# A change to a kernel

A Trainium2 kernel in raw Bass. Each change is traced through the code before it is run; then its result is given, and at the end why.

## The reference

~~~python
import numpy as np
import jax
import jax.numpy as jnp
def _softmax(x, axis=-1):
    return jax.nn.softmax(x, axis=axis)
def _gelu(x):
    return jax.nn.gelu(x, approximate=True)
def _silu(x):
    return jax.nn.silu(x)
def _sigmoid(x):
    return jax.nn.sigmoid(x)
def _layernorm(x, axis=-1, eps=1e-05):
    m = jnp.mean(x, axis=axis, keepdims=True)
    v = jnp.var(x, axis=axis, keepdims=True)
    return (x - m) / jnp.sqrt(v + eps)
def _scatter_add(tgt, idx, src, axis=0):
    return tgt.at[idx].add(src)
def _segment_sum(src, seg, n):
    return jax.ops.segment_sum(src, seg, n)
kernel_name = 'mk_gnn_resnorm_d2_gnn_r16_c739b2'
def setup_inputs(seed: int=0):
    np.random.seed(seed)
    _w = jnp.asarray
    def _rec_inputs():
        import jax
        import jax.numpy as jnp
        _gk = jax.random.key(seed)
        x = -0.0006008 + 1.001 * jax.random.normal(jax.random.fold_in(_gk, 1), (6250, 256), jnp.float32)
        src = jax.random.randint(jax.random.fold_in(_gk, 2), (100000,), 0, 6250, jnp.int32)
        dst = jnp.minimum((6250 * jax.random.uniform(jax.random.fold_in(_gk, 3), (100000,)) ** 2.0).astype(jnp.int32), 99999)
        _o = jnp.argsort(dst, stable=True)
        src = src[_o]
        dst = dst[_o]
        edge_attr_64 = 0.000312547 + 1.00004 * jax.random.normal(jax.random.fold_in(_gk, 11), (100000, 64), jnp.float32)
        return (x, src, dst, edge_attr_64)
    x, src, dst, edge_attr_64 = _rec_inputs()
    def _L0_gnn_setup():
        import jax, jax.numpy as jnp
        import numpy as np
        N, E, H, DE = (625, 15625, 256, 64)
        EPS = 1e-05
        def _lin_init(k, fan_in, shape):
            s = 1.0 / np.sqrt(fan_in)
            return jax.random.uniform(k, shape, jnp.float32, -s, s)
        key = jax.random.key(seed)
        ks = jax.random.split(key, 12)
        x = jax.random.normal(ks[0], (N, H), jnp.float32)
        edge_index = jax.random.randint(ks[1], (2, E), 0, N)
        edge_attr = jax.random.normal(ks[2], (E, DE), jnp.float32)
        d_in = H + DE
        W1 = _lin_init(ks[3], d_in, (d_in, H))
        b1 = _lin_init(ks[4], d_in, (H,))
        W2 = _lin_init(ks[5], H, (H, H))
        b2 = _lin_init(ks[6], H, (H,))
        Wg = _lin_init(ks[7], d_in, (d_in, H))
        bg = _lin_init(ks[8], d_in, (H,))
        gamma = jnp.ones((H,), jnp.float32)
        beta = jnp.zeros((H,), jnp.float32)
        return {'x': x, 'edge_index': edge_index, 'edge_attr': edge_attr, 'W1': W1, 'b1': b1, 'W2': W2, 'b2': b2, 'Wg': Wg, 'bg': bg, 'gamma': gamma, 'beta': beta}
    _L0_gnn_all = _L0_gnn_setup()
    _L0_gnn_in = {k: v for k, v in _L0_gnn_all.items() if k in ('W1', 'b1', 'W2', 'b2', 'Wg', 'bg', 'gamma', 'beta')}
    del _L0_gnn_all
    def _L1_gnn_setup():
        import jax, jax.numpy as jnp
        import numpy as np
        N_NODES = 3125
        N_EDGES = 50000
        N_FEAT = 256
        N_CLASSES = 256
        K_HOPS = 2
        key = jax.random.key(seed)
        k1, k2, k3 = jax.random.split(key, 3)
        x = jax.random.normal(k1, (N_NODES, N_FEAT), dtype=jnp.float32)
        edge_index = jax.random.randint(k2, (2, N_EDGES), 0, N_NODES, dtype=jnp.int32)
        W = jax.random.normal(k3, (N_CLASSES, N_FEAT), dtype=jnp.float32) * 0.05
        b = jnp.zeros((N_CLASSES,), dtype=jnp.float32)
        return {'x': x, 'edge_index': edge_index, 'W': W, 'b': b}
    _L1_gnn_all = _L1_gnn_setup()
    _L1_gnn_in = {k: v for k, v in _L1_gnn_all.items() if k in ('W', 'b')}
    del _L1_gnn_all
    return {'x': x, 'src': src, 'dst': dst, 'edge_attr_64': edge_attr_64, 'L0_gnn_W1': _L0_gnn_in['W1'], 'L0_gnn_b1': _L0_gnn_in['b1'], 'L0_gnn_W2': _L0_gnn_in['W2'], 'L0_gnn_b2': _L0_gnn_in['b2'], 'L0_gnn_Wg': _L0_gnn_in['Wg'], 'L0_gnn_bg': _L0_gnn_in['bg'], 'L0_gnn_gamma': _L0_gnn_in['gamma'], 'L0_gnn_beta': _L0_gnn_in['beta'], 'L1_gnn_W': _L1_gnn_in['W'], 'L1_gnn_b': _L1_gnn_in['b']}
def reference(x, src, dst, edge_attr_64, L0_gnn_W1, L0_gnn_b1, L0_gnn_W2, L0_gnn_b2, L0_gnn_Wg, L0_gnn_bg, L0_gnn_gamma, L0_gnn_beta, L1_gnn_W, L1_gnn_b):
    import jax
    import jax.numpy as jnp
    def _L0_gnn_ref(x, edge_index, edge_attr, W1, b1, W2, b2, Wg, bg, gamma, beta):
        import jax, jax.numpy as jnp
        import numpy as np
        N, E, H, DE = (625, 15625, 256, 64)
        EPS = 1e-05
        def _lin_init(k, fan_in, shape):
            s = 1.0 / np.sqrt(fan_in)
            return jax.random.uniform(k, shape, jnp.float32, -s, s)
        src, dst = (edge_index[0], edge_index[1])
        ei = jnp.concatenate([x[src], edge_attr], axis=-1)
        core = jnp.maximum(ei @ W1 + b1, 0.0) @ W2 + b2
        gate = jax.nn.sigmoid(ei @ Wg + bg)
        msg = gate * core
        agg = jax.ops.segment_sum(msg, dst, num_segments=x.shape[0])
        out = agg + x
        mu = jnp.mean(out, axis=-1, keepdims=True)
        var = jnp.var(out, axis=-1, keepdims=True)
        out = (out - mu) * jax.lax.rsqrt(var + EPS) * gamma + beta
        return out
    def _L1_gnn_ref(x, edge_index, W, b):
        import jax, jax.numpy as jnp
        import numpy as np
        N_NODES = 3125
        N_EDGES = 50000
        N_FEAT = 256
        N_CLASSES = 256
        K_HOPS = 2
        n = x.shape[0]
        loop = jnp.arange(n, dtype=edge_index.dtype)
        row = jnp.concatenate([edge_index[0], loop])
        col = jnp.concatenate([edge_index[1], loop])
        deg = jax.ops.segment_sum(jnp.ones_like(col, dtype=x.dtype), col, num_segments=n)
        dinv = jnp.where(deg > 0, jax.lax.rsqrt(deg), jnp.zeros_like(deg))
        norm = dinv[row] * dinv[col]
        def hop(h, _):
            msg = h[row] * norm[:, None]
            h_new = jax.ops.segment_sum(msg, col, num_segments=n)
            return (h_new, None)
        h, _ = jax.lax.scan(hop, x, None, length=K_HOPS)
        logits = h @ W.T + b
        return jax.nn.log_softmax(logits, axis=1)
    edge_index = jnp.stack([src, dst])
    x = _layernorm(x + _L0_gnn_ref(x, edge_index, edge_attr_64, L0_gnn_W1, L0_gnn_b1, L0_gnn_W2, L0_gnn_b2, L0_gnn_Wg, L0_gnn_bg, L0_gnn_gamma, L0_gnn_beta), axis=-1)
    x = _layernorm(x + _L1_gnn_ref(x, edge_index, L1_gnn_W, L1_gnn_b), axis=-1)
    return x
_drawn_inputs = setup_inputs
def setup_inputs(seed=0):
    import zlib
    import numpy as np
    out = dict(_drawn_inputs(seed))
    spreads = {'L0_gnn_gamma': (1.0, 0.2), 'L0_gnn_beta': (0.0, 0.1), 'L1_gnn_b': (0.0, 0.1)}
    factors = {'L0_gnn_bg': 8.0}
    for name, (base, spread) in spreads.items():
        noise = np.random.default_rng([zlib.crc32(name.encode()), seed]).standard_normal(out[name].shape)
        drawn = base * np.exp(spread * noise) if base else spread * noise
        out[name] = jnp.asarray(drawn.astype(out[name].dtype))
    for name, factor in factors.items():
        out[name] = (out[name] * factor).astype(out[name].dtype)
    return out
~~~

## The kernel

This version passes the check below. Parts that the changes do not touch are left out, as marked.

~~~python
import math
from contextlib import ExitStack
import numpy as np
import concourse.bass as bass
import concourse.mybir as mybir
P = 128
GROUP = 512
TILES = 4
STEP = 2 * TILES
HOP_SLOTS = 4
HOT_TURNS = 4
HOP_STEP = HOP_SLOTS * TILES
# ... lines 13 to 46 left out
class Dense:
# ... lines 48 to 102 left out
    def banks_of(self, e):
        wide = self.unit(e)[2] * self.per_block > 512
        return [2 * (e % 2), 2 * (e % 2) + 1] if wide else [e % 4]
# ... lines 106 to 133 left out
def gnn_kernel(nc, x, src, dst, edge_attr, W1, b1, W2, b2, Wg, bg, gamma, beta, Wl, bl, out):
    N, H = x.shape
    E, DE = edge_attr.shape
    KC = H // P
    H2 = 2 * H
    NG = -(-E // GROUP)
    R = NG // 2
    HR = NG // HOP_SLOTS
    NT = NG * TILES
    OVERLAP = NG * GROUP - E
# ... lines 144 to 147 left out
    HP = H + 2
    assert KC * P == H and 2 * DE == P and NG % HOP_SLOTS == 0 and R <= P and OVERLAP < GROUP
# ... lines 150 to 158 left out
    SPARSE = NG - DENSE
# ... lines 160 to 170 left out
    with ExitStack() as ctx:
# ... lines 172 to 182 left out
        EDGE_AT = 50176
# ... lines 184 to 189 left out
        ea = at("ea", EDGE_AT + 12288, [P, 2, TILES, DE])
# ... lines 191 to 198 left out
        msg_lo = at("msg_lo", 83456, [P, STEP, H], F32R)
        msg_hi = at("msg_hi", 91712, [P, STEP, HP], F32R)
# ... lines 201 to 230 left out
        codes_at = [CODES_AT + CODE_ROOM * n for n in range(CODES)]
        codes = [at(f"codes{n}", where, [P, NB * WIDEST], F16) for n, where in enumerate(codes_at)]
        low_hot = [at(f"low_hot{n}", where + 1568, [P, P], F16) for n, where in enumerate(codes_at)]
        carry = at("carry", 115072, [P, 2, CARRIES, NB], F16)
        assert 4 * CARRIES * NB <= 117120 - 115072
        code_base = at("code_base", 112800, [P, NE])
        code_base_i = code_base.bitcast(I32)
        assert 2 * NB * WIDEST <= 1568 and 256 + 1568 <= CODE_ROOM and CODES_AT + CODES * CODE_ROOM <= 112800
        assert 99904 + 5 * ROW <= 112800 and 112800 + 4 * NE <= 115072
        hot = at("hot", 120064, [P, STEP, P])
        hot_window = at("hot_window", 120064, [P, STEP, P], F32R)
        hot_half = at("hot_half", 120064, [P, HOT_TURNS * TILES, P], F16)
        dst_t = at("dst_t", 124160, [P, NT])
        strips = at("strips", 119168, [P, STRIPS, NB], F16)
        carry_c = at("carry_c", 117120, [P, NE - SHARED])
        assert 117120 + 4 * (NE - SHARED) <= 119168 and NE <= ND
        gamma_all = at("gamma_all", 115072, [P, H])
        beta_all = at("beta_all", 116096, [P, H])
        far_rows = at("far_rows", 115072, [P, TILES, H])
        ident = sb("ident", [P, P])
        ones = sb("ones", [P, P])
        iota = sb("iota", [P, P])
        wide = sb("wide", [P, NB * WIDEST], F16)
        place_i = sb("place_i", [P, 1], I32)
        place = sb("place", [P, 1])
        place_f = sb("place_f", [P, 1])
        block_starts = sb("block_starts", [P, NB])
        pair = 2 * GROUP
        x3 = x3_room.rearrange("p (t n) -> p t n", n=H)
        assert 9 * pair <= (NB - 1) * H
        def rows_at(k, dt):
            return x3_room[:, k * pair:(k + 1) * pair].bitcast(dt).rearrange("p (s e) -> p s e", s=2)
        index_rows = x3_room[:, 0:3 * pair].rearrange("p (k s e) -> p k s e", k=3, s=2)
        dst_rows, src_rows, lo_i = (rows_at(k, I32) for k in range(3, 6))
        setup_room = x3_room[:, 6 * pair:9 * pair]
        iota_i = setup_room[:, 0:P].bitcast(I32)
        block_i = setup_room[:, P:P + NB].bitcast(I32)
        tile_min, tile_top, tile_span = (setup_room[:, 256 + 8 * k:264 + 8 * k] for k in range(3))
        base_f, top_f, span_f = (setup_room[:, 280 + 2 * k:282 + 2 * k] for k in range(3))
        span_max = setup_room[:, 286:287]
        widest, outside, agrees, low_chunk = (setup_room[0:1, 288 + k:289 + k] for k in range(4))
        least_base, too_low = setup_room[0:1, 292:294], setup_room[0:1, 296:296 + 2 * (NC - 1)]
        min_rows, span_rows = (setup_room[:, 512 * k:512 * k + 8 * DR].rearrange("p (j r) -> p j r", j=8)
                               for k in range(1, 3))
# ... lines 275 to 285 left out
        first_row = sb("first_row", [P, NG])
        next_row = sb("next_row", [P, NG])
# ... lines 288 to 310 left out
        msg = room[:, 0:STEP * H].rearrange("p (u n) -> p u n", u=STEP)
# ... lines 312 to 316 left out
        gate_product gate_seeded gate_ready core_seeded core_done msg_ready msg_upper msg_split0 msg_split1 hot_ready scattered agg_added
        slow_hot slow_scattered slow_added
        node_work node_rows node_scaled dinv_squared counts_cleared w_l_stored final_loaded
# ... lines 320 to 324 left out
        S = {n: sem(n) for n in names}
# ... lines 326 to 346 left out
        def over_groups(engine, step, first, last):
# ... lines 348 to 352 left out
            for g in range(NG - 6, last):
                step(g // 2, g % 2)
        def msg_of(table, s, half):
            return table[:, TILES * s + 2 * half:TILES * s + 2 * half + 2, 0:H]
        def at_group(stage, i, s, lag):
            turn, slot = i + (s + lag) // 2, (s + lag) % 2
            if not isinstance(turn, int) or 0 <= 2 * turn + slot < NG:
                stage(turn, slot, 2 * turn + slot)
# ... lines 361 to 394 left out
        complete = [2 * math.ceil((math.ceil(E * math.sqrt(P * CHUNK * (c + 1) / N) / GROUP) + MARGIN) / 2)
                    for c in range(NC - 1)] + [NG]
# ... lines 397 to 410 left out
        assert all(g % 2 == 0 for g in upper_at) and stored_at[-1] <= NG - 4 and begins[NC - 2] + CHUNK < NG
# ... lines 412 to 452 left out
        def at_tile(stage, half):
            n = tile_in(half)
            if n is not None:
                stage(n)
        def at_chunk(stage, half, lag, first=0):
            for q in range(NC):
                if half == max(last_halves[CHUNK * (q + 1) - 1] + lag, first if q == NC - 2 else 0):
                    stage(q)
# ... lines 461 to 489 left out
            return banks[:, of[0]:of[0] + 2, 0:width // 2 * NB].rearrange("p h (w b) -> p b h w", b=NB)
        def in_blocks_of(e, first, width):
            rows = counts[:, :, ds(first, width)]
            return rows if len(plan.banks_of(e)) == 1 else rows.rearrange("p b (h w) -> p b h w", h=2)
        def added(e):
            return min(e, SHARED)
        @block.sync
        def _(sp):
            def load_rows(to, of):
                sp.dma_start(to, of).then_inc(S["rows_loaded"], 16)
            def load_x(c):
                for rows, parts_of, tiles in chunk_pieces(c):
                    sp.dma_start(agg[parts_of, tiles, 0:H], by_block(x, rows)).then_inc(S[f"x_loaded{c}"], 16)
            pairs = 2 * GROUP
            main, full = EDGE_ROWS * pairs, (R - 1) * pairs
            for rows, index in ((dst_rows, dst), (src_rows, src)):
                load_rows(rows[0:EDGE_ROWS, :, :], index[0:main].rearrange("(r s e) -> r s e", s=2, e=GROUP))
                load_rows(rows[EDGE_ROWS:R - 1, :, :], index[main:full].rearrange("(r s e) -> r s e", s=2, e=GROUP))
                load_rows(rows[R - 1:R, 0, :], index[full:full + GROUP].rearrange("(r e) -> r e", r=1))
                load_rows(rows[R - 1:R, 1, :], index[E - GROUP:E].rearrange("(r e) -> r e", r=1))
            for c in range(NC - 1):
                load_x(c)
            sp.wait_ge(S["agg_cleared"], 1)
            load_x(NC - 1)
            sp.wait_ge(S["w_copied"], 1)
            sp.dma_start(w_l_saved, w_l_store).then_inc(S["w_l_stored"], 16)
            sp.wait_ge(S["fits_known"], 1)
            sp.wait_ge(S["agg_cleared"], 2)
            for c in range(NC):
                for rows, parts_of, tiles in chunk_pieces(c):
                    sp.dma_start(x3[parts_of, tiles, :], by_block(x, rows)).then_inc(S[f"x3_moved{c}"], 16)
            def load_ea(i, s):
                g = 2 * i + s
                wait_count(sp, S["ea_split"], g - 1)
                if isinstance(g, int):
                    e0 = min(GROUP * g, E - GROUP)
                    rows = edge_attr[e0:e0 + GROUP, :]
                else:
                    rows = edge_attr[ds(GROUP * g, GROUP), :]
                sp.dma_start(ea[:, s, :, :], rows.rearrange("(p j) d -> p j d", j=TILES)).then_inc(
                    S[f"ea_loaded{s}"], 16)
            def store_parts(k, c):
                sp.wait_ge(S[f"h{k}_part_ready"], parts_until(k, c))
                for rows, parts_of, tiles in chunk_pieces(c):
                    sp.dma_start(by_block(hop_table[k], rows), parts[parts_of, tiles, :]).then_inc(S[f"hop_stored{k}"], 16)
            def keep_x3(c):
                sp.wait_ge(S["node_rows"], rows_until(c))
                if c == NC - 1:
                    sp.wait_ge(S["node_work"], NODE_END - OWN_ROWS)
                sp.dma_start(by_block(x3_saved, whole_rows(c)), x3[:, CHUNK * c:CHUNK * (c + 1), :]).then_inc(
                    S[f"x3_moved{c}"], 16)
            def load_edges(first, last):
                with sp.Fori(first, last) as i:
                    for s in range(2):
                        load_ea(i, s)
            in_order = sp.value_load(fits[0:1, 0:1], min_val=0, max_val=1)
            with sp.If(in_order):
# ... lines 547 to 565 left out
            with sp.Else():
# ... lines 567 to 575 left out
            for m in range(KEPT_BLOCKS):
                j = m % BLOCKS
                sp.wait_ge(S["evac_done"], plan.complete(m) + 1)
                sp.wait_ge(S["column_added"], added(plan.complete(m) + 1))
                sp.dma_start(counts_saved[m], counts[:, 0:NB, P * j:P * (j + 1)]).then_inc(S[f"counts_kept{j}"], 16)
            for c in in_turn:
                store_parts(1, c)
            def load_x3(q):
                c = LAST[q]
                sp.wait_ge(S[f"x3_moved{c}"], 16 * (chunk_copies(c) + KEPT))
                if q < NC - 1:
                    wait_count(sp, S[f"y_stored{q % 2}"], 16 * (q // 2))
                else:
                    sp.wait_ge(S["h1_multiplied"], NM)
                sp.dma_start(last_rows(q), by_block(x3_saved, whole_rows(c))).then_inc(S[f"x3_moved{c}"], 16)
            sp.wait_ge(S["h0_multiplied"], NM)
            sp.wait_ge(S["w_l_stored"], 16)
            sp.dma_start(w_l_turned.rearrange("p k n -> p (k n)"), w_l_saved).then_inc(S["final_loaded"], 16)
            sp.dma_start(bias_l, bl.partition_broadcast(P)).then_inc(S["final_loaded"], 16)
            for kept in range(BLOCKS):
                sp.wait_ge(S[f"counts_kept{kept}"], 16 * (KEPT_BLOCKS // BLOCKS))
            loaded = 0
            for i in range(KEPT_BLOCKS):
                if i == 0:
                    sp.wait_ge(S["part_free"], NC)
                elif i < RING:
                    sp.wait_ge(S["h1_multiplied"], BLOCKS)
                else:
# ... lines 604 to 606 left out
                    sp.wait_ge(S["h1_multiplied"], BLOCKS + i - RING + 1)
                wait_count(sp, S[f"counts_back{i % RING}"], 16 * (i // RING))
                sp.dma_start(ring[:, i % RING, :, :], counts_saved[late_blocks[BLOCKS + i]]).then_inc(
# ... lines 610 to 614 left out
            for j in range(RING):
                sp.wait_ge(S[f"counts_back{j}"], 16 * len(range(j, KEPT_BLOCKS, RING)))
            for q in range(loaded, NC):
                load_x3(q)
            for s in range(2):
                sp.wait_ge(S[f"y_stored{s}"], 16 * sum(chunk_copies(LAST[q]) for q in range(s, NC, 2)))
        @block.gpsimd
        def _(pool):
            nc.gpsimd.memset(agg[:, NB - 1, :], 0.0).then_inc(S["agg_cleared"], 1)
            nc.gpsimd.memset(ident[:, :], 0.0).then_inc(S["iota_made"], 1)
            nc.gpsimd.iota(iota_i, pattern=[[1, P]], base=0, channel_multiplier=0).then_inc(S["iota_made"], 1)
            nc.gpsimd.iota(block_i, pattern=[[-P, NB]], base=0, channel_multiplier=0).then_inc(S["iota_made"], 1)
            nc.gpsimd.iota(place_i[:, :], pattern=[[1, 1]], base=0, channel_multiplier=1).then_inc(S["iota_made"], 1)
            nc.gpsimd.iota(wide_i, pattern=[[1, NB * WIDEST]], base=0, channel_multiplier=0).then_inc(
# ... lines 629 to 643 left out
                        pattern=[[1, GROUP]], channel_multiplier=-2 * GROUP).then_inc(S["pool_masked"], 1)
            def gather(table, rows, slots, first, done, free, g):
                n = g - first
                for semaphore, each in free:
                    wait_count(pool, S[semaphore], each * (n - slots + 1))
                for j in range(TILES):
                    c = TILES * g + j
                    pool.indirect_dma_start(
                        out=rows[:, n % slots, j, :], out_offset=None, in_=table[:, :],
                        in_offset=bass.IndirectOffsetOnAxis(ap=src_t[:, c:c + 1], axis=0),
                    ).then_inc(S[f"{done}{n % slots}"], 16)
            def add_beta(c):
                pool.wait_ge(S["setup_loaded"], 16 * SETUP_LOADS)
                pool.wait_ge(S[f"x3_moved{c}"], 16 * chunk_copies(c))
                tiles = x3[:, CHUNK * c:CHUNK * (c + 1), :]
                nc.gpsimd.tensor_tensor(tiles, tiles, beta_all.unsqueeze(1).to_broadcast([P, CHUNK, H]),
                                        ALU.add).then_inc(S["beta_added"], 1)
            pool.wait_ge(S["tables_copied"], 1)
            pool.wait_ge(S["w_l_stored"], 16)
            for c in range(NC):
                add_beta(c)
            for n in range(P_SLOTS):
                pool.wait_ge(S[f"p_stored{n}"], 16 * -(-(NB - n) // P_SLOTS))
            def lower_msg(g):
                pool.wait_ge(S["msg_upper"], 2 * g + 1)
                nc.gpsimd.tensor_tensor(msg_of(msg_lo, g % 2, 0), msg_of(msg, g % 2, 0), msg_of(msg_hi, g % 2, 0).bitcast(F32),
                                        ALU.subtract).then_inc(S["msg_split0"], 1)
            for g in range(NG):
                if g >= 4:
                    lower_msg(g - 4)
                gather(p_table, gathered, 2, 0, "p_gathered", (("hidden_product", KC), ("gate_seeded", 2)), g)
            for g in range(NG - 4, NG):
                lower_msg(g)
            pool.wait_ge(S["hop_stored0"], 16 * all_copies)
            for g in range(DENSE, NG):
                gather(hop_table[0], hop_rows, HOP_SLOTS, DENSE, "h0_gathered", (("h0_scattered", 1),), g)
            pool.wait_ge(S["hop_stored1"], 16 * all_copies)
            for g in range(DENSE, NG):
                gather(hop_table[1], hop_rows, HOP_SLOTS, DENSE, "h1_gathered", (("h1_scattered", 1),), g)
        @block.tensor
        def _(pe):
            pe.wait_ge(S["consts_ready"], 2)
            def turn_x(t):
                if t % CHUNK == 0:
                    pe.wait_ge(S[f"x_loaded{t // CHUNK}"], 16 * chunk_copies(t // CHUNK))
                    if t // CHUNK == NC - 1:
                        pe.wait_ge(S["agg_cleared"], 1)
                wait_count(pe, S["xa_ready"], t - 1)
                for k in range(KC):
                    last = nc.tensor.transpose(banks[:, t % 2, k * P:(k + 1) * P],
                                               agg[:, t, k * P:(k + 1) * P], ident[:, :])
                last.then_inc(S["xa_turned"], 1)
            def product_x(t):
                pe.wait_ge(S["xa_ready"], t + 1)
                wait_count(pe, S["p_ready"], t - 1)
                for k in range(KC):
# ... lines 700 to 800 left out
            def scatter(turn, s, g):
# ... lines 802 to 805 left out
                for j in range(TILES):
                    u = TILES * s + j
                    if j % 2 == 0:
                        pe.wait_ge(S[f"msg_split{j // 2}"], g + 1)
                    nc.tensor.matmul(banks[:, 6, 0:HP], hot_window[:, u, :], msg_hi[:, u, :], start=opens and j == 0, stop=False,
                                     skip_group_check=True)
                    last = nc.tensor.matmul(banks[:, 6, 0:H], hot_window[:, u, :], msg_lo[:, u, :], start=False,
                                            stop=closes and j == TILES - 1, skip_group_check=True)
                last.then_inc(S["scattered"], 1)
            def scatter_anywhere(turn, s, g):
                for half in range(2):
                    pe.wait_ge(S[f"msg_split{half}"], g + 1)
                pe.sem_inc(S["slow_begun"], 1)
                with pe.Fori(0, NB) as w:
                    pe.wait_ge(S["slow_hot"], g * NB + w + 1)
                    pe.wait_ge(S["slow_added"], g * NB + w + 1)
                    for u in range(TILES * s, TILES * (s + 1)):
                        nc.tensor.matmul(banks[:, 6, 0:HD], hot[:, u, :], msg_hi[:, u, 0:HD].bitcast(F32),
                                         start=u == TILES * s, stop=False, skip_group_check=True)
                        last = nc.tensor.matmul(banks[:, 6, 0:H], hot[:, u, :], msg_lo[:, u, :].bitcast(F32), start=False,
# ... lines 826 to 829 left out
            def edge_steps(scatter_stage, looped):
                def step(i, s):
                    at_group(core_product, i, s, 0)
                    at_group(hidden_product, i, s, 2)
                    at_group(gate_product, i, s, 2)
                    at_group(scatter_stage, i, s, -1)
                    at_group(turn_ea, i, s, 4)
                if looped:
                    over_groups(pe, step, -5, NG + 1)
                else:
                    for g in range(-5, NG + 1):
# ... lines 841 to 858 left out
            with pe.If(in_order):
                edge_steps(scatter, False)
                pe.wait_ge(S["hidden_ready"], KC * NG)
                pe.wait_ge(S["gate_ready"], 2 * NG)
# ... lines 863 to 1029 left out
        def _(act):
# ... lines 1031 to 1058 left out
                    copy_x(t)
                if t >= 2:
                    store_p(t - 2)
            def round_ea(turn, s, g):
                act.wait_ge(S[f"ea_loaded{s}"], 16 * (turn + 1))
                wait_count(act, S["ea_turned"], g - 1)
                nc.scalar.copy(ea_split[:, s, :, 0, :], ea[:, s, :, :]).then_inc(S["ea_rounded"], 1)
            def copy_ea(turn, s, g):
                act.wait_ge(S["ea_turned"], g + 1)
                wait_count(act, S["gate_product"], 2 * (g - 1))
                nc.scalar.copy(ea_turned_sb[:, s, :], banks[:, 7, :]).then_inc(S["ea_ready"], 1)
            def upper_hidden(k):
                def stage(turn, s, g):
                    if k == 0:
                        wait_count(act, S["core_done"], 2 * (g - 1))
                    act.wait_ge(S["hidden_product"], 2 * g + k + 1)
                    nc.scalar.activation(hidden_hi[s][k], banks[:, k, :], ACT.Relu).then_inc(S["hidden_upper"], 1)
                return stage
            def upper_msg(half):
                def stage(turn, s, g):
                    act.wait_ge(S["msg_ready"], 2 * g + half + 1)
                    nc.scalar.copy(msg_of(msg_hi, s, half), msg_of(msg, s, half)).then_inc(S["msg_upper"], 1)
                return stage
            def seed_core(turn, s, g):
                for half in range(2):
                    wait_count(act, S["msg_ready"], 2 * g + half - 1)
                    nc.scalar.copy(banks[:, 4 + half, :].rearrange("p (j n) -> p j n", j=2),
                                   bias_core.unsqueeze(1).to_broadcast([P, 2, H])).then_inc(S["core_seeded"], 1)
            def open_gate(turn, s, g):
                for half in range(2):
                    act.wait_ge(S["gate_product"], 2 * g + half + 1)
                    wait_count(act, S["msg_ready"], 2 * g + half - 3)
                    nc.scalar.activation(gate[s][:, 2 * half:2 * half + 2, :],
                                         banks[:, 2 + half, :].rearrange("p (j n) -> p j n", j=2),
                                         ACT.Sigmoid).then_inc(S["gate_ready"], 1)
            def seed_gate(turn, s, g):
                act.wait_ge(S[f"p_gathered{s}"], 16 * TILES * (turn + 1))
                for half in range(2):
                    wait_count(act, S["gate_ready"], 2 * g + half - 1)
                    nc.scalar.copy(banks[:, 2 + half, :].rearrange("p (j n) -> p j n", j=2),
                                   gathered[:, s, 2 * half:2 * half + 2, H:H2]).then_inc(S["gate_seeded"], 1)
            def normed_row(c, j):
                act.wait_ge(S["node_work"], NODE_PIECES * (c + 1))
                rows = x3[:, CHUNK * c + j, :]
                nc.scalar.activation(rows, rows, ACT.Identity, scale=deviation[:, c % 2, 0, j:j + 1],
                                     bias=shift[:, c % 2, j:j + 1]).then_inc(S["node_rows"], 1)
            def scaled_row(c, j):
                act.wait_ge(S["node_rows"], rows_until(c) - CHUNK + j + 1)
                t = CHUNK * c + j
                nc.scalar.activation(agg[:, t, 0:H], x3[:, t, :], ACT.Copy, scale=dinv[:, t:t + 1]).then_inc(
                    S["node_scaled"], 1)
            def node_rows(c):
                first = OWN_ROWS if c == NC - 1 else 0
                for j in range(first, CHUNK):
                    normed_row(c, j)
                for j in range(first, CHUNK):
                    scaled_row(c, j)
            def node_rows_at(g):
                for c in range(NC - 2):
                    j = g - begins[c + 1]
                    if 0 <= j < CHUNK:
                        normed_row(c, j)
                    if 1 <= j <= CHUNK:
                        scaled_row(c, j - 1)
            def step(i, s, in_order=True):
                at_group(copy_ea, i, s, 3)
                at_group(round_ea, i, s, 5)
                if in_order and isinstance(i, int):
                    node_rows_at(2 * i + s)
                at_group(seed_gate, i, s, 2)
                at_group(upper_msg(0), i, s, 0)
                at_group(upper_hidden(0), i, s, 2)
                at_group(upper_msg(1), i, s, 0)
                at_group(upper_hidden(1), i, s, 2)
                at_group(seed_core, i, s, 1)
                at_group(open_gate, i, s, 2)
            def upper_rows(c):
                tiles = slice(CHUNK * c, CHUNK * (c + 1))
                act.wait_ge(S["node_scaled"], rows_until(c))
                if c == NC - 1:
                    act.wait_ge(S["node_work"], NODE_END)
                act.wait_ge(S[f"x3_moved{c}"], 16 * (chunk_copies(c) + KEPT))
                nc.scalar.activation(parts[:, tiles, 0:H], agg[:, tiles, 0:H], ACT.Copy, scale=UPPER).then_inc(
                    S["h0_part_upper"], CHUNK)
            def upper_hop_rows(c):
                tiles = slice(CHUNK * c, CHUNK * (c + 1))
                act.wait_ge(S[f"scaled{c}"], CHUNK)
                if c < NC - 1:
                    act.wait_ge(S["part_free"], c + 1)
                else:
                    act.wait_ge(S["h0_multiplied"], NM)
                nc.scalar.activation(parts[:, tiles, 0:H], agg[:, tiles, 0:H], ACT.Copy, scale=UPPER).then_inc(
                    S["h1_part_upper"], CHUNK)
            coming = []
            def load_bases(first):
                if first < NE:
                    _, values = nc.values_load_multi_w_load_instructions(
                        code_base_i[0:1, first:min(first + BASES, NE)], engines=[mybir.EngineType.Activation], min_val=0,
# ... lines 1157 to 1227 left out
            with act.If(in_order):
                for g in range(-5, NG):
# ... lines 1230 to 1237 left out
            with act.Else():
                over_groups(act, lambda i, s: step(i, s, False), -5, NG)
                act.wait_ge(S["agg_added"], NG)
# ... lines 1241 to 1246 left out
        def _(dve):
# ... lines 1248 to 1255 left out
            nc.vector.tensor_copy(iota[:, :], iota_i)
            nc.vector.tensor_copy(wide[:, :], wide_i)
# ... lines 1258 to 1267 left out
            nc.vector.tensor_tensor(tile_span[0:R, :], tile_top[0:R, :], tile_min[0:R, :], ALU.subtract)
# ... lines 1269 to 1272 left out
            then(nc.vector.tensor_tensor(span_f[0:R, :], top_f[0:R, :], base_f[0:R, :], ALU.subtract))
# ... lines 1274 to 1278 left out
            for of, to in ((tile_min, min_rows), (tile_span, span_rows)):
                last = nc.vector.tensor_tensor(to[0:DR, :, :], ident[0:DR, 0:DR].unsqueeze(1).to_broadcast([DR, STEP, DR]),
                                               of[0:DR, :].unsqueeze(2).to_broadcast([DR, STEP, DR]), ALU.mult)
# ... lines 1282 to 1313 left out
            def prepare_codes():
# ... lines 1315 to 1319 left out
                for first, end, many, _ in plan.runs:
                    if many > 1:
                        of_unit = min_c[:, first:end].rearrange("p (u j) -> p u j", j=many)
                        then(nc.vector.tensor_copy(of_unit[:, :, 1:many], of_unit[:, :, 0:1].to_broadcast(
                            [P, (end - first) // many, many - 1])))
            def code_segment(k):
# ... lines 1326 to 1330 left out
                for e, end, firsts in plan.pieces(k):
                    nc.vector.tensor_scalar(code_base[:, e:end], min_c[:, firsts], start, 0.0, ALU.subtract, ALU.max)
# ... lines 1333 to 1335 left out
                then(nc.vector.tensor_tensor(code, dst_c[:, tiles], base, ALU.subtract))
# ... lines 1337 to 1357 left out
            def check_positions():
                then(nc.vector.memset(bad, 0.0))
                for lag, op in ((-SLACK, ALU.is_lt), (SLACK, ALU.is_gt)):
# ... lines 1361 to 1365 left out
                    if lag < 0:
                        then(nc.vector.tensor_tensor(expected, least, some, ALU.subtract))
            def check_spans():
                then(nc.vector.tensor_tensor(some, least, spans, ALU.add))
                for first, end, many, width in plan.runs:
                    of = tile_no[:, 0:(end - first) // many]
                    then(nc.vector.tensor_tensor(of, some[:, first + many - 1:end:many], least[:, first:end:many], ALU.subtract))
# ... lines 1373 to 1376 left out
                then(nc.vector.tensor_tensor(tile_no[:, before], some[:, before], least[:, after], ALU.subtract))
                accuse(CARRY_FROM - 2, ND - 2, tile_no[:, before], 0.0, ALU.is_ge)
                then(nc.vector.tensor_tensor(some[:, 0:ND - 1], some[:, 0:ND - 1], least[:, 1:ND], ALU.subtract))
                accuse(0, ND - 1, some[:, 0:ND - 1], 0.0, ALU.is_gt)
            def check_steps():
                for first, end, many, width in plan.runs:
                    count = (end - first) // many - (end == ND)
                    of = some[:, 0:count]
                    then(nc.vector.tensor_tensor(of, least[:, first + many:first + many * count + 1:many],
                                                 least[:, first:first + many * count:many], ALU.subtract))
                    accuse(0, count, of, width, ALU.is_ge)
                then(nc.vector.tensor_tensor(some[:, 0:ND - RUN], least[:, RUN:ND], least[:, 0:ND - RUN], ALU.subtract))
                accuse(0, ND - RUN, some[:, 0:ND - RUN], 0.0, ALU.is_le)
            def decide():
# ... lines 1391 to 1396 left out
                for k in range(SEGMENTS):
                    for e, end, firsts in plan.pieces(k):
                        nc.vector.tensor_scalar(some[:, e:end], expected[:, firsts], plan.span * float(k), 0.0, ALU.subtract,
# ... lines 1400 to 1405 left out
            def split_rows():
# ... lines 1407 to 1423 left out
                nc.vector.tensor_single_scalar(first_of_hop[:, :], first_row[:, DENSE:NG], 1.0 / UPPER, ALU.mult)
                nc.vector.tensor_single_scalar(next_of_hop[:, :], next_row[:, DENSE:NG], 1.0 / UPPER, ALU.mult)
            def split_weights():
                dve.wait_ge(S["setup_loaded"], 16 * SETUP_LOADS)
                then(nc.vector.tensor_copy(w_e_hi[:, :], w_e[:, :]))
                nc.vector.tensor_tensor(w_e_lo[:, :], w_e[:, :], w_e_hi[:, :].bitcast(F32), ALU.subtract).then_inc(
                    S["w_split"], 1)
                then(nc.vector.tensor_copy(w_2_hi[:, :, :], w_2))
                nc.vector.tensor_tensor(w_2_lo[:, :, :], w_2, w_2_hi[:, :, :].bitcast(F32), ALU.subtract).then_inc(
# ... lines 1433 to 1468 left out
                dve.wait_ge(S[f"p_stored{s}"], 16 * -(-(NB - s) // P_SLOTS))
            dve.wait_ge(S["p_product"], NB)
            dve.wait_ge(S["agg_cleared"], 4)
            nc.vector.tensor_copy(msg_hi[:, :, H:HP], ones[:, 0:2 * STEP].rearrange("p (u n) -> p u n", u=STEP))
            def lower_ea(turn, s, g):
                dve.wait_ge(S["ea_rounded"], g + 1)
                nc.vector.tensor_tensor(ea_split[:, s, :, 1, :], ea[:, s, :, :], ea_split[:, s, :, 0, :].bitcast(F32),
                                        ALU.subtract).then_inc(S["ea_split"], 1)
            def lower_hidden(k):
                def stage(turn, s, g):
                    dve.wait_ge(S["hidden_upper"], 2 * g + k + 1)
                    nc.vector.scalar_tensor_tensor(out=hidden_lo[s][k], in0=banks[:, k, :], scalar=0.0,
                                                   in1=hidden_hi[s][k].bitcast(F32), op0=ALU.max,
                                                   op1=ALU.subtract).then_inc(S["hidden_ready"], 1)
                return stage
            def message(turn, s, g):
                wait_count(dve, S["scattered"], g - 1)
                for half in range(2):
                    dve.wait_ge(S["core_done"], 2 * g + half + 1)
                    dve.wait_ge(S["gate_ready"], 2 * g + half + 1)
                    nc.vector.tensor_tensor(msg_of(msg, s, half), banks[:, 4 + half, :].rearrange("p (j n) -> p j n", j=2),
                                            gate[s][:, 2 * half:2 * half + 2, :], ALU.mult).then_inc(S["msg_ready"], 1)
            def lower_msg(turn, s, g):
                dve.wait_ge(S["msg_upper"], 2 * g + 2)
                nc.vector.tensor_tensor(msg_of(msg_lo, s, 1), msg_of(msg, s, 1), msg_of(msg_hi, s, 1).bitcast(F32),
                                        ALU.subtract).then_inc(S["msg_split1"], 1)
            def one_hot(turn, s, g):
                wait_count(dve, S["scattered"], g - 1)
                columns = (lo_t[:, TILES * g:TILES * (g + 1)] if isinstance(g, int) else lo_t[:, ds(TILES * g, TILES)])
                nc.vector.tensor_tensor(hot_window[:, TILES * s:TILES * (s + 1), :],
                                        iota[:, :].unsqueeze(1).to_broadcast([P, TILES, P]),
                                        columns.unsqueeze(2).to_broadcast([P, TILES, P]),
                                        ALU.is_equal).then_inc(S["hot_ready"], 1)
            def add_window(turn, s, g):
                if in_pair(g):
                    if s == 0:
                        return
                    s, g, end = 0, g - 1, g + 1
                else:
                    end = g + 1
                at = base_row[0:1, s, turn:turn + 1] if isinstance(turn, int) else base_row[0:1, s, ds(turn, 1)]
                row = dve.value_load(at, min_val=0, max_val=NB - 1)
                dve.wait_ge(S["scattered"], end)
                wait_count(dve, S["agg_added"], adds_until(g))
                for later, takes in ((0, first_row), (1, next_row)):
                    where = block_of(agg, row + later, HD)
                    last = nc.vector.scalar_tensor_tensor(out=where, in0=banks[:, 6, 0:HD], scalar=column(takes, g),
                                                          in1=where, op0=ALU.mult, op1=ALU.add)
                last.then_inc(S["agg_added"], 1)
            def add_anywhere(turn, s, g):
                with dve.Fori(0, NB) as w:
                    dve.wait_ge(S["slow_added"], g * NB + w + 1)
                    for j in range(TILES):
                        last = nc.vector.tensor_scalar(hot[:, TILES * s + j, :], iota[:, :], column(dst_t, TILES * g + j),
                                                       column(block_starts, w), ALU.subtract, ALU.is_equal)
# ... lines 1524 to 1529 left out
            def step_anywhere(i, s):
                at_group(add_anywhere, i, s, -2)
                at_group(lower_msg, i, s, -1)
                at_group(lower_ea, i, s, 5)
                at_group(message, i, s, 0)
                at_group(lower_hidden(0), i, s, 2)
                at_group(lower_hidden(1), i, s, 2)
# ... lines 1537 to 1557 left out
            def node_piece(c, q):
# ... lines 1559 to 1579 left out
                if n == 0:
                    rows = agg[:, L * c + j, 0:H]
                    return nc.vector.scalar_tensor_tensor(out=rows, in0=rows, scalar=moments[:, 0, j, 0:1], in1=gamma_all,
                                                          op0=ALU.subtract, op1=ALU.mult)
# ... lines 1584 to 1618 left out
            def lower_rows(k, c, tiles):
                dve.wait_ge(S[f"h{k}_part_upper"], parts_until(k, c))
                nc.vector.scalar_tensor_tensor(out=parts[:, tiles, H:H2], in0=agg[:, tiles, 0:H], scalar=UPPER,
                                               in1=parts[:, tiles, 0:H], op0=ALU.mult, op1=ALU.subtract).then_inc(
# ... lines 1623 to 1637 left out
            def step_in_order(i, s):
# ... lines 1639 to 1642 left out
                at_group(add_window, i, s, -2)
                at_group(lower_msg, i, s, -1)
                node_work_at(0)
                at_group(lower_ea, i, s, 5)
                node_work_at(1)
                at_group(message, i, s, 0)
                at_group(one_hot, i, s, 0)
                node_work_at(2)
                at_group(lower_hidden(0), i, s, 2)
                at_group(lower_hidden(1), i, s, 2)
# ... lines 1653 to 1656 left out
            def make_codes(a):
# ... lines 1658 to 1665 left out
                nc.vector.tensor_scalar(low[:, :], wide[:, 0:P], low_c[:, n:n + 1], None, ALU.is_equal)
                u = e - SHARED
                if a == tile_entries[e][0] and u >= 0 and u % CARRIES == 0:
                    many = min(CARRIES, NE - e)
                    nc.vector.tensor_tensor(carry[:, u // CARRIES % 2, 0:many, :],
                                            wide[:, 0:NB].unsqueeze(1).to_broadcast([P, many, NB]),
                                            carry_c[:, u:u + many].unsqueeze(2).to_broadcast([P, many, NB]), ALU.is_equal)
                nc.vector.tensor_scalar(code[:, 0:columns], wide[:, 0:columns], code_c[:, a:a + 1], None,
# ... lines 1674 to 1691 left out
            def hot_hop(k, turn):
# ... lines 1693 to 1697 left out
                nc.vector.tensor_tensor(hot_half[:, first:first + TILES, :],
                                        wide[:, 0:P].unsqueeze(1).to_broadcast([P, TILES, P]),
                                        lo_t[:, t:t + TILES].unsqueeze(2).to_broadcast([P, TILES, P]),
# ... lines 1701 to 1753 left out
            def finish(q):
                of, rows = slice(CHUNK * q, CHUNK * (q + 1)), last_rows(q)
                dve.wait_ge(S["lse_ready"], q + 1)
                then(nc.vector.tensor_tensor(last_less[:, of], less_top[:, of], lse[:, of], ALU.subtract))
                then(nc.vector.tensor_tensor(last_mean[:, of], last_moments[:, of, 0], last_less[:, of], ALU.add))
                nc.vector.tensor_tensor(last_less[:, of], last_less[:, of], last_mean[:, of], ALU.subtract)
# ... lines 1760 to 1863 left out
            def add_everywhere(k, g, spread_by, scale):
                hop_of = f"h{k}_"
                dve.sem_inc(S["slow_begun"], 1)
                with dve.Fori(0, NB) as w:
                    dve.wait_ge(S[hop_of + "slow_added"], g * NB + w + 1)
                    for j in range(TILES):
                        last = nc.vector.tensor_scalar(spread_by[:, j, :], iota[:, :], column(dst_t, TILES * g + j),
                                                       column(block_starts, w), ALU.subtract, ALU.is_equal)
# ... lines 1872 to 1877 left out
            def hop_anywhere(k):
# ... lines 1879 to 1884 left out
                with dve.Fori(DENSE, NG) as g:
# ... lines 1886 to 1901 left out
            with dve.If(in_order):
                for g in range(-5, NG + 2):
                    step_in_order(g // 2, g % 2)
                dve.wait_ge(S["agg_added"], adds_until(NG))
# ... lines 1906 to 1914 left out
            with dve.Else():
                done[0] = so_far
                dve.sem_inc(S["slow_added"], 1)
                over_groups(dve, step_anywhere, -5, NG + 2)
                dve.wait_ge(S["agg_added"], NG)
# ... lines 1920 to 1947 left out
~~~

## The check

Each version is built for the chip and then run in the instruction-level simulator with its race detector on. The run must end, and the outputs must be finite and agree with the reference within bounds. A version can fail by a data race, a semaphore race, a deadlock, NaN or inf, wrong values, a read of memory that it has not written, or a refusal by the build. The simulator fills memory that was never written with NaN and refuses most reads of bytes that still belong to an earlier tile.

## Change 1, to the kernel above

~~~diff
--- before.py
+++ after.py
@@ -250,6 +250,7 @@
         ident = sb("ident", [P, P])
         ones = sb("ones", [P, P])
         iota = sb("iota", [P, P])
+        covered_t = ea.rearrange("p s t d -> p (s t d)").bitcast(BF16)[:, 0:128]
         wide = sb("wide", [P, NB * WIDEST], F16)
         place_i = sb("place_i", [P, 1], I32)
         place = sb("place", [P, 1])
@@ -509,6 +510,8 @@
                 load_rows(rows[R - 1:R, 1, :], index[E - GROUP:E].rearrange("(r e) -> r e", r=1))
             for c in range(NC - 1):
                 load_x(c)
+            sp.dma_start_transpose(out=covered_t[:, :], in_=edge_attr[0:128, :].bitcast(BF16)).then_inc(S["w_l_stored"], 16)
+            sp.wait_ge(S["w_l_stored"], 16)
             sp.wait_ge(S["agg_cleared"], 1)
             load_x(NC - 1)
             sp.wait_ge(S["w_copied"], 1)
~~~

### Trace

1. The diff has two hunks.
 - Hunk 1 adds `covered_t`, the bf16 view of `ea`, columns 0:128. It makes no allocation.
 - Hunk 2 adds, on the sync queue after `load_x(0..NC-2)`, a transposing DMA from `edge_attr[0:128, :]` into `covered_t`. It increments `w_l_stored` by 16 and is followed by `sp.wait_ge(S["w_l_stored"], 16)`.

2. Shapes. `edge_attr` is [100000, 64] fp32, so 128 rows bitcast to bf16 give [128, 128]. `ea` is [P, 2, 4, 64] fp32, or 512 fp32 = 2048 bytes a partition, which is 1024 bf16. Columns 0:128 take 256 bytes. Source and destination are both 128 by 128.

3. Is the operand legal? DMA & Descriptors in the Trainium skill asks for a hardware-DGE queue, an SBUF destination, a 2-byte dtype, partitions in a multiple of 16 and 32-byte alignment. The queue is sync, the dtype is bf16, and the start is 50176 + 12288 = 62464 = 32 * 1952. All are met. The definition of `BF16` is in left-out lines.

4. Can the low halves of fp32 words do harm as bf16? Some are NaN patterns, but a transpose does no arithmetic, and no printed line reads `covered_t`. `load_ea(0, 0)` later rewrites all of `ea[:, 0]`, 1024 bytes a partition, which covers the 256 bytes.

5. Does that rewrite race with the transpose? The added wait needs 16, and nothing earlier increments `w_l_stored`: its other printed increment is on `w_l_saved`, further down the same queue. So the transpose has landed before sync goes on. Whether another setup name shares bytes 62464 to 62719 lies in left-out lines.

6. Does the added wait hang? The transpose waits for nothing and posts 16. The next lines, `agg_cleared` 1 and `w_copied` 1, are produced by other engines; no printed producer needs anything that sync now delays. No second transposing stream appears in the printed lines.

7. Count `w_l_stored` through the program. It starts at 0. After the transpose it is 16. `sp.dma_start(w_l_saved, w_l_store).then_inc(S["w_l_stored"], 16)` then raises it to 32. Before the change, that store alone took it from 0 to 16.

8. Which waits use it? The gpsimd queue has `pool.wait_ge(S["w_l_stored"], 16)` before `add_beta`. Sync has `sp.wait_ge(S["w_l_stored"], 16)` before loading `w_l_turned`. Both stay at 16, and no printed wait asks for 32.

9. Could a wait of 16 be met by a mix of the two DMAs? The store is issued only after sync has seen all 16 of the transpose, so the first 16 always belong to the transpose. The increments are in order and the threshold has one meaning; no semaphore race follows. That meaning is now the wrong one.

10. Follow the reload: `sp.dma_start(w_l_turned.rearrange("p k n -> p (k n)"), w_l_saved)`. It reads DRAM that the store writes. Its waits are `h0_multiplied` at NM and `w_l_stored` at 16. The second is already true before the store is issued.

11. Does being on one queue order them? The skill's DMA page says two DMAs through the same engine are not ordered: the earlier one may not have finished writing, and the completion semaphore is what orders them. `w_l_stored` does not order the write and read of `w_l_saved`.

12. The gpsimd side: its wait guarded reuse of `w_l_store` after the store had read it. Now gpsimd may pass once `tables_copied` and the transpose are done. The address of `w_l_store` is in left-out lines, so a second conflict there is possible but not established.

13. Would values be wrong first? In time the store precedes the reload by the whole edge phase, so the number would very likely be right. A race detector goes by ordering, though, and step 11 leaves no wait on the store's own full count on any printed path.

14. Weighing: shape, alignment and the overwrite of `ea` close. The likely fault is the DRAM pair on `w_l_saved`; the possible earlier one is the reuse of `w_l_store`. Both would be unordered memory accesses if no other wait orders them, so the forecast is a data race. A build refusal or an overlap with a hidden setup buffer remains a lesser risk.

Verdict before the run: it fails with a data race (chance of passing: 6 in 100).

### Result

The version produced NaN or inf.

~~~text
NonfiniteError: in_edge_attr_64 has 30 nan elements, 0.18310546875%
~~~

## Why change 1 failed

Another version passed the same check. Against the failing version (the hunks that bear on the fault; 4 others are left out):

~~~diff
--- before.py
+++ after.py
@@ -250,7 +250,6 @@
         ident = sb("ident", [P, P])
         ones = sb("ones", [P, P])
         iota = sb("iota", [P, P])
-        covered_t = ea.rearrange("p s t d -> p (s t d)").bitcast(BF16)[:, 0:128]
         wide = sb("wide", [P, NB * WIDEST], F16)
         place_i = sb("place_i", [P, 1], I32)
         place = sb("place", [P, 1])
@@ -510,8 +509,6 @@
                 load_rows(rows[R - 1:R, 1, :], index[E - GROUP:E].rearrange("(r e) -> r e", r=1))
             for c in range(NC - 1):
                 load_x(c)
-            sp.dma_start_transpose(out=covered_t[:, :], in_=edge_attr[0:128, :].bitcast(BF16)).then_inc(S["w_l_stored"], 16)
-            sp.wait_ge(S["w_l_stored"], 16)
             sp.wait_ge(S["agg_cleared"], 1)
             load_x(NC - 1)
             sp.wait_ge(S["w_copied"], 1)
~~~

The added line `sp.dma_start_transpose(out=covered_t[:, :], in_=edge_attr[0:128, :].bitcast(BF16))` reads fp32 data as bf16. The view is 128 by 128, or 16384 elements, and 30/16384 = 0.18310546875%, exactly the message's share.

Half of these elements, 8192, are the low halves of fp32 words: nearly random mantissa bits. As bf16, such a half is NaN when its eight exponent bits are all ones and its seven mantissa bits are not all zero. That gives about 8192 × 1/256 × 127/128 ≈ 32, close to 30. The high halves keep the sign and exponent of finite normal draws, so they give none.

The deciding rule comes from the message: the simulator checks the source's values in the dtype of the access and stops on NaN, even for a move. The message does not name the instruction, but the size and tensor fit only this read.

Hunks 1 and 2 of the repair remove the view and the transfer, so the cause is gone. The Trainium skill describes the DMA transpose as reordering data, and `load_ea(0, 0)` rewrites the bytes before use. The NaN patterns therefore likely harm no chip (not run); only the checker objects.

The trace in hindsight. Step 4 went wrong: "Some are NaN patterns, but a transpose does no arithmetic". It found the patterns, then assumed that only arithmetic or a later reader of `covered_t` could bring them to notice. It never asked whether the checker tests the source of a move, though the check lists NaN or inf as a failure of its own. Counting the low halves would have predicted about 32 NaN elements in the first 128 rows.

Step 14 also ranked wrongly. The transpose stands ahead of the store into `w_l_saved` on the same queue, with a completion wait between them, so its read is met before either race the trace named.

Of steps 9 to 12, this stands by the code: the transpose's 16 satisfies the waits meant for the store. No run shows what that does, since the simulator stopped at the NaN. The passing version lacks it: there the store is the only printed increment of `w_l_stored`, so 16 means the store has landed. By the DMA page of the skill, a DMA that reads what an earlier DMA writes can see stale data without a completion wait.

To carry over. When a change bitcasts fp32 data to bf16 for a DMA, count the low halves that form NaN patterns and expect this simulator to reject the read, even where the bytes are only moved and never used. Also check whether an added increment satisfies an existing wait on the same semaphore early.
